# A change to a kernel

A Trainium2 kernel in raw Bass. Each change is traced through the code before it is run; then its result is given, and at the end why.

## The inputs

From the reference program:

~~~python
kernel_name = 'mk_adaln_d2_jaxref_r8_4f40ed'
~~~

The reference program's inputs, by name, type and shape:

~~~text
L0_attn_x: float32 [16, 512, 128]
L0_attn_w_attn: float32 [128, 384]
L0_attn_w_proj: float32 [128, 128]
L0_ffn_W_r: float32 [128, 128]
L0_ffn_W_k: float32 [128, 128]
L0_ffn_W_v: float32 [128, 128]
L0_ffn_mu_r: float32 [128]
L0_ffn_mu_k: float32 [128]
L0_c: float32 [16, 128]
L0_wmod: float32 [128, 768]
L1_attn_Wq: float32 [128, 128]
L1_attn_Wk: float32 [128, 128]
L1_attn_Wv: float32 [128, 128]
L1_attn_Wg: float32 [128, 128]
L1_attn_Wo: float32 [128, 128]
L1_attn_gn_w: float32 [128]
L1_attn_gn_b: float32 [128]
L1_ffn_Wqkv: float32 [384, 128]
L1_ffn_bqkv: float32 [384]
L1_ffn_Wo: float32 [128, 128]
L1_ffn_bo: float32 [128]
L1_ffn_g1: float32 [128]
L1_ffn_be1: float32 [128]
L1_ffn_g2: float32 [128]
L1_ffn_be2: float32 [128]
L1_ffn_Wg: float32 [8, 128]
L1_ffn_W1: float32 [8, 128, 512]
L1_ffn_b1: float32 [8, 512]
L1_ffn_W2: float32 [8, 512, 128]
L1_ffn_b2: float32 [8, 128]
L1_c: float32 [16, 128]
L1_wmod: float32 [128, 768]
~~~

## The kernel

This version passes the check below. Parts that the changes do not touch are left out, as marked.

~~~python
from contextlib import ExitStack
import concourse.bass as bass
from concourse import mybir
F32 = mybir.dt.float32
I32 = mybir.dt.int32
U32 = mybir.dt.uint32
ALU = mybir.AluOpType
ACT = mybir.ActivationFunctionType
AX = mybir.AxisListType
B, T, C = 16, 512, 128
P = 128
TPB = T // P
NT = B * TPB
# ... lines 14 to 21 left out
CAP = B * T + P
# ... lines 23 to 30 left out
def wait(e, sem, value):
    if isinstance(value, int) and value <= 0:
        return
    e.wait_ge(sem, value)
def prologue(nc, A, K):
    with ExitStack() as ctx:
        sb = lambda n, s, d=F32: ctx.enter_context(nc.sbuf_tensor(n, s, d))
        sem = lambda n: ctx.enter_context(nc.semaphore(n))
# ... lines 39 to 64 left out
        def diagonals(e, g, done):
            if g >= 2:
                e.wait_ge(wg_ps, g - 1)
            e.tensor_tensor(diag[:, g % 2, :, :], K.ident[:, :].unsqueeze(1).to_broadcast([P, 4, P]),
                            gates[:, g // 4, 4 * (g % 4):4 * (g % 4) + 4].unsqueeze(2).to_broadcast([P, 4, P]),
                            ALU.mult).then_inc(done, 1)
        with nc.Block() as block:
# ... lines 72 to 162 left out
            def _(v):
# ... lines 164 to 168 left out
                def clamp(out, x, tmp):
                    link(v.scalar_tensor_tensor(out=tmp[0], in0=x, scalar=-1.0, in1=x, op0=ALU.mult, op1=ALU.max))
                    link(v.tensor_scalar(tmp[1], x, 0.0, 2.0, ALU.is_ge, ALU.mult))
                    link(v.tensor_scalar(tmp[0], tmp[0], GATE_MIN, None, ALU.max))
                    link(v.scalar_tensor_tensor(out=out, in0=tmp[1], scalar=-1.0, in1=tmp[0],
                                                op0=ALU.add, op1=ALU.mult))
# ... lines 175 to 203 left out
def finish_stats_vector(v, K, var_ready, std_ready, rstd_ready, part=0, n=slice(0, NT)):
# ... lines 205 to 208 left out
    v.scalar_tensor_tensor(out=K.std[:, n], in0=K.diff[:, n], scalar=P / 4.0, in1=K.diff[:, n],
                           op0=ALU.mult, op1=ALU.mult).then_inc(var_ready, 1)
# ... lines 211 to 217 left out
    v.scalar_tensor_tensor(out=K.nmr[:, n], in0=K.diff[:, n], scalar=-0.5, in1=K.rstd[:, n],
                           op0=ALU.mult, op1=ALU.mult).then_inc(rstd_ready, 1)
# ... lines 220 to 226 left out
def attention(nc, A, K, layer):
# ... lines 228 to 231 left out
    with ExitStack() as ctx:
        sb = lambda n, s, d=F32: ctx.enter_context(nc.sbuf_tensor(f"a{layer}_{n}", s, d))
        sem = lambda n: ctx.enter_context(nc.semaphore(f"a{layer}_{n}"))
# ... lines 235 to 237 left out
        xn = sb("xn", [P, TPB, P])
        hT = sb("hT", [P, TPB * P])
        qk = sb("qk", [P, TPB, 2 * P])
        vv = sb("vv", [P, TPB, H, J])
        kv = sb("kv", [P, 2, H, J, D])
        tt = sb("tt", [P, 2, H, J, D + 1])
        R = sb("R", [P, H, J])
# ... lines 245 to 254 left out
        else:
            ra = sb("ra", [P, 2, 2 * P])
            rb = sb("rb", [P, 2, 2 * P])
            gate = sb("gate", [P, 2 * T])
# ... lines 259 to 275 left out
        proj_ps, x_done, bn_done, x_out = sem("proj_ps"), sem("x_done"), sem("bn_done"), sem("x_out")
# ... lines 277 to 292 left out
        def pe_transpose_x(pe, b):
            for t in range(TPB):
# ... lines 295 to 337 left out
        def vec_qk(v, b, t, start=False):
# ... lines 339 to 346 left out
            else:
                v.wait_ge(v_ready, m + 1)
                wait(v, qk_ready, m - 1)
                v.tensor_tensor(ra[:, t % 2, :], pQ[:, 0:2 * P], K.rope_c[:, t, :], ALU.mult).then_inc(rope_b, 1)
# ... lines 351 to 353 left out
                v.tensor_tensor(rv[:, :, 0, :], pv[:, :, 1, :], sv[:, :, 0, :], ALU.mult).then_inc(rope_b, 1)
                v.tensor_tensor(rv[:, :, 1, :], pv[:, :, 0, :], sv[:, :, 1, :], ALU.mult).then_inc(rope_read, 1)
# ... lines 356 to 361 left out
        def pool_kv(pool, n, t):
# ... lines 363 to 366 left out
            pool.tensor_tensor(kv[:, t % 2, :, :, :], kk.unsqueeze(2).to_broadcast([P, H, J, D]),
                               vv[:, t, :, :].unsqueeze(3).to_broadcast([P, H, J, D]), ALU.mult).then_inc(kv_ready, 1)
# ... lines 369 to 399 left out
        def pe_project(pe, b, t):
            m = 4 * b + t
            pe.wait_ge(yT_ready, m + 1)
            wait(pe, x_done, m)
# ... lines 404 to 426 left out
        def pool_gate(pool, b, t, half):
# ... lines 428 to 431 left out
            pool.tensor_tensor(yT[:, :], yaff[:, :], gate[:, half * T + t * P:half * T + (t + 1) * P],
                               ALU.mult).then_inc(yT_ready, 1)
        def vec_products(v, b, t):
# ... lines 435 to 437 left out
            for c, (h0, h1) in enumerate(heads):
                v.wait_ge(u_done, 3 * n + c + 1)
                v.tensor_tensor(tt[:, t % 2, h0:h1, :, 0:D],
                                pS[c][:, 0:(h1 - h0) * SC].rearrange("p (h j i) -> p h j i", i=D, j=J),
                                q[:, h0:h1, :].unsqueeze(2).to_broadcast([P, h1 - h0, J, D]),
                                ALU.mult).then_inc(t_done, 1)
        def vec_state(v, b, t):
            v.wait_ge(p_done, 3 * b + t + 1)
            wait(v, inter_ps, 3 * b + t)
            v.tensor_tensor(R[:, :, :], pR[:, 0:H * J].rearrange("p (h j) -> p h j", h=H), K.blk[:, :, 0:J],
                            ALU.mult).then_inc(r_ready, 1)
# ... lines 449 to 467 left out
        def act_square(act, b, t):
# ... lines 469 to 471 left out
            act.activation(sq[:, :], nd[:, t % 2, :, :].rearrange("p h j -> p (h j)"), ACT.Square)\
# ... lines 473 to 491 left out
        def vec_y(v, n, t):
            v.wait_ge(rec_done, n + 1)
            wait(v, y_T, n)
            v.tensor_tensor(y[:, :].rearrange("p (h j) -> p h j", h=H), nd[:, t % 2, :, 0:D],
                            rec.unsqueeze(2).to_broadcast([P, H, D]), ALU.mult).then_inc(y_ready, 1)
        def vec_residual(v, b, t):
            m = 4 * b + t
            v.wait_ge(proj_ps, m + 1)
            wait(v, x_done, m)
            x = tile(K.X, m)
            v.tensor_tensor(x, pO[:, 0:P], x, ALU.add).then_inc(x_done, 1)
        def act_gate(act, b, half):
            act.wait_ge(gate_ps, b + 1)
            wait(act, yT_ready, 4 * (b - 1))
            act.activation(gate[:, half * T:(half + 1) * T], pT[:, :], ACT.Silu).then_inc(gate_ready, 1)
# ... lines 507 to 509 left out
        def pe_batch(pe, b, last=False, first=False):
            for t in range(TPB):
# ... lines 512 to 530 left out
        def act_batch(act, b, half, last=False, more=True):
            for t in range(TPB):
# ... lines 533 to 553 left out
        def vec_batch(v, b, last=False):
            for t in range(TPB):
# ... lines 556 to 578 left out
        def pool_batch(pool, b, half, last=False):
            for t in range(TPB):
# ... lines 581 to 588 left out
        with nc.Block() as block:
            @block.tensor
            def _(pe):
                pe_transpose_x(pe, 0)
                for t in range(TPB):
# ... lines 594 to 611 left out
            def _(act):
                finish_stats_scalar(act, K, var_ready, std_ready, rstd_ready)
                act.wait_ge(ones_set, 1)
                for t in range(TPB):
                    act_normalise(act, 0, t)
                act_modulate(act, 0)
                for t in range(TPB):
                    act_qkv(act, 0, t, start=True)
                for t in range(TPB):
# ... lines 621 to 639 left out
            def _(v):
                v.memset(vv[:, :, :, :], 1.0).then_inc(ones_set, 1)
                finish_stats_vector(v, K, var_ready, std_ready, rstd_ready)
                for t in range(TPB):
                    vec_qk(v, 0, t, start=True)
                vec_batch(v, 0)
                with v.Fori(1, B - 1) as b:
                    vec_batch(v, b)
                vec_batch(v, B - 1, last=True)
                vec_sum(v, B - 1, 3)
                if layer == 1:
                    vec_var(v, NT - 1)
                vec_residual(v, B - 1, 1)
                if layer == 0:
                    vec_den(v, NT - 1, 3)
                vec_rec(v, NT - 1)
                vec_y(v, NT - 1, 3)
                for t in (2, 3):
                    vec_residual(v, B - 1, t)
                v.wait_ge(x_done, NT)
                if layer == 1:
                    v.wait_ge(x_back, 4 * 16)
                    for n in range(8):
                        tile_stats(v, K, K.X, n, bn_done)
                    v.wait_ge(bn_done, 8)
                    finish_stats_vector(v, K, var_ready, std_ready, rstd_ready, 1, slice(0, 8))
                if layer == 0:
                    for n in range(NT - 4, NT):
                        tile_stats(v, K, K.X, n, bn_done)
            @block.gpsimd
            def _(pool):
                if layer == 1:
                    pool.tensor_tensor(K.gw[:, :], K.rows[:, 2, :], K.tab[:, 2, :], ALU.mult).then_inc(gw_ready, 1)
                    for t in range(3):
                        pool_rope(pool, 0, t)
                pool_kv(pool, 0, 0)
                pool_batch(pool, 0, 0)
                with pool.Fori(0, B // 2 - 1) as i:
                    pool_batch(pool, 2 * i + 1, 1)
                    pool_batch(pool, 2 * i + 2, 0)
                pool_batch(pool, B - 1, 1, last=True)
                if layer == 1:
                    for t in (1, 2, 3):
                        pool_gate(pool, B - 1, t, 1)
            @block.sync
            def _(sp):
                if layer == 0:
                    row = lambda v: v.rearrange("(a n) -> a n", a=1)
                    sp.dma_start(K.rope_c[:, :, :], A["k_rope_c"].rearrange("(t p) n -> p t n", p=P)).then_inc(tab_in, 16)
                    sp.dma_start(K.rope_s[:, :, :], A["k_rope_s"].rearrange("(t p) n -> p t n", p=P)).then_inc(tab_in, 16)
                    sp.dma_start(K.mask[:, :], A["k_mask"]).then_inc(tab_in, 16)
                    for i, v in enumerate(("g1", "be1", "g2", "be2")):
                        sp.dma_start(K.rows[:, i, :], row(A["L1_ffn_" + v]).to_broadcast([P, P])).then_inc(tab_in, 16)
                    sp.dma_start(K.w1[:, :, 0:DF], A["L1_ffn_W1"].rearrange("e d f -> d e f")).then_inc(tab_in, 16)
                    sp.dma_start(K.w2[:, :, :, :], A["L1_ffn_W2"].rearrange("e (c p) f -> p e c f", p=P)).then_inc(tab_in, 16)
                    sp.dma_start(K.w1[:, :, DF + FC:], A["L1_ffn_b2"].rearrange("(a e) f -> a e f", a=1)
                                 .to_broadcast([P, E, P])).then_inc(tab_in, 16)
                    sp.wait_ge(tab_in, 10 * 16)
                if layer == 1:
                    by_batch = A["xs"].rearrange("(t p b) f -> b p t f", p=P, t=TPB)
                    by_group = A["xs"].rearrange("(g n p) f -> g p n f", p=P, n=4)
                    with sp.Fori(0, B - 1) as b:
                        sp.wait_ge(x_done, 4 * b + 4)
                        sp.dma_start(by_batch[ds(b, 1), :, :, :].rearrange("o p t f -> (o p) t f"),
                                     K.X[:, ds(4 * b, 4), :]).then_inc(x_out, 16)
                    for t in range(TPB):
                        sp.wait_ge(x_done, 4 * (B - 1) + t + 1)
                        sp.dma_start(by_batch[B - 1, :, t, :], K.X[:, 4 * (B - 1) + t, :]).then_inc(x_out, 16)
                        if t == 0:
                            sp.wait_ge(x_out, 16 * B)
                            for g in range(4):
                                sp.dma_start(K.X[:, 4 * g:4 * g + 4, :], by_group[g]).then_inc(x_back, 16)
                    sp.wait_ge(x_out, 16 * (B + 3))
                    sp.wait_ge(x_back, 4 * 16)
                    sp.wait_ge(gw_ready, 1)
def token_shift_ffn(nc, A, K):
    with ExitStack() as ctx:
        sb = lambda n, s, d=F32: ctx.enter_context(nc.sbuf_tensor(f"f_{n}", s, d))
        sem = lambda n: ctx.enter_context(nc.semaphore(f"f_{n}"))
        pb = lambda n: [ctx.enter_context(nc.psum_tensor(f"f_{n}{i}", [P, 512], F32)) for i in range(2)]
# ... lines 720 to 731 stand in the diff
        router_ps, router_done = sem("router_ps"), sem("router_done")
        prep_in, prep_set, rows_ps, rows_ready, prep_ps, prep_done = (
            sem("prep_in"), sem("prep_set"), sem("rows_ps"), sem("rows_ready"), sem("prep_ps"), sem("prep_done"))
        cols_ps = (pK[1], pR[1])
        b1_ps, wgc_ps, c8_ps = pV[0][:, 0:E * FC], pV[0][:, 32:32 + E], pV[0][:, 40:40 + E]
        bias_ps = [pV[0][:, 48 + E * i:48 + E * i + E] for i in range(3)]
        wo_ps, router_o = pV[0][:, P:2 * P], pV[1][:, 0:E]
        def act_normalise(act, b):
            for t in range(TPB):
                wait(act, xn_T, 4 * b - 3 + t)
                act.activation(xn[:, t, :], K.X[:, ds(4 * b + t, 1), :].rearrange("p a f -> p (a f)"), ACT.Identity,
                               bias=K.nmr[:, ds(4 * b + t, 1)], scale=K.rstd[:, ds(4 * b + t, 1)]).then_inc(xn_ready, 1)
        def act_h(act, b, p):
            act.wait_ge(xn_T, 4 * b + 4)
            wait(act, xr_ready, b - 1)
            act.activation(h[:, p, 1:T + 1], pT[p][:, :], ACT.Identity, bias=K.mod[:, SB0, ds(b, 1)],
                           scale=K.mod[:, CB0, ds(b, 1)]).then_inc(h_ready, 1)
        def pe_h(pe, b, p):
            for t in range(TPB):
                pe.wait_ge(xn_ready, 4 * b + t + 1)
                if t == 0:
                    wait(pe, h_ready, b - 1)
                pe.transpose(pT[p][:, t * P:(t + 1) * P], xn[:, t, :], K.ident[:, :]).then_inc(xn_T, 1)
        def pool_diff(pool, b, p):
            pool.wait_ge(h_ready, b + 1)
            wait(pool, xr_ready, b - 1)
            pool.tensor_tensor(d[:, p, :], h[:, p, 1:T + 1], h[:, p, 0:T], ALU.subtract).then_inc(d_ready, 1)
        def vec_mix(v, b, p):
            v.wait_ge(d_ready, b + 1)
            wait(v, k_ps, b - 1)
            v.scalar_tensor_tensor(out=xk[:, p, :], in0=d[:, p, :], scalar=K.cols[:, MU_K:MU_K + 1],
                                   in1=h[:, p, 0:T], op0=ALU.mult, op1=ALU.add).then_inc(xk_ready, 1)
            wait(v, r_ps, b - 1)
            v.scalar_tensor_tensor(out=xr[:, p, :], in0=d[:, p, :], scalar=K.cols[:, MU_R:MU_R + 1],
                                   in1=h[:, p, 0:T], op0=ALU.mult, op1=ALU.add).then_inc(xr_ready, 1)
        def pe_kr(pe, b, p):
            pe.wait_ge(xk_ready, b + 1)
            wait(pe, kr_ready, b - 1)
            pe.matmul(pK[p][:, :], K.W[:, W_KT, :], xk[:, p, :], start=True, stop=True).then_inc(k_ps, 1)
            pe.wait_ge(xr_ready, b + 1)
            wait(pe, sg_ready, b - 1)
            for t in range(TPB):
                mm = pe.matmul(pR[p][:, t * P:(t + 1) * P], xr[:, p, t * P:(t + 1) * P], K.W[:, W_RT, :],
                               start=True, stop=True)
            mm.then_inc(r_ps, 1)
# ... lines 777 to 810 stand in the diff
                at = 32 * (e % 4)
                pe.matmul(pV[e // 4][at:at + 32, :], be1[:, 0:32], K.w1[:, e, 0:DF], start=True, stop=True,
                               skip_group_check=True)
            pe.transpose(cols_ps[0][:, 0:P], K.bo[:, :], K.ident[:, :]).then_inc(rows_ps, 1)
        def vec_rows(v):
            v.wait_ge(rows_ps, 1)
            for k in range(2):
                v.tensor_copy(b1_rows[:, k, :], pV[k][:, :]).then_inc(rows_ready, 1)
            v.tensor_copy(bo_col[:, :], cols_ps[0][:, 0:E]).then_inc(rows_ready, 1)
        def pe_columns(pe):
            pe.wait_ge(rows_ready, 3)
            for k in range(2):
                for c in range(FC):
                    pe.transpose(cols_ps[k][:, c * P:(c + 1) * P], b1_rows[:, k, c * P:(c + 1) * P], K.ident[:, :])
            pe.wait_ge(prep_in, 2 * 16)
            pe.transpose(b1_ps, b1_raw[:, :], K.ident[0:E * FC, 0:E * FC])
            pe.matmul(wgc_ps, mean[:, :], wg1[:, :], start=True, stop=True)
            pe.matmul(c8_ps, be1[:, :], K.wg8[:, :], start=True, stop=True)
            pe.transpose(wo_ps, K.W[:, W_FO, :], K.ident[:, :])
            for i, w in enumerate((W_FQ, W_FK, W_FV)):
                mm = pe.matmul(bias_ps[i], K.W[:, w, :], bo_col[:, :], start=True, stop=True)
            mm.then_inc(prep_ps, 1)
        def vec_columns(v):
            v.wait_ge(prep_ps, 1)
            b1 = K.w1[:, :, DF:DF + FC]
            v.tensor_copy(b1, b1_ps.rearrange("p (e c) -> p e c", c=FC)).then_inc(prep_done, 1)
            v.tensor_copy(K.wv[:, P:], wgc_ps).then_inc(prep_done, 1)
            v.tensor_copy(wo_t[:, :], wo_ps).then_inc(prep_done, 1)
            v.tensor_copy(K.c8[:, :], c8_ps).then_inc(prep_done, 1)
            for i, to in enumerate((BQ, BK)):
                v.tensor_tensor(K.cols[:, to:to + 1], K.cols[:, to:to + 1], bias_ps[i][:, 0:1], ALU.subtract).then_inc(prep_done, 1)
            v.tensor_scalar(K.cols[:, BVO:BVO + 1], bias_ps[2][:, 0:1], -1.0, None, ALU.mult).then_inc(prep_done, 1)
            v.wait_ge(prep_done, 7)
            for k in range(2):
                v.tensor_tensor(b1[:, 4 * k:4 * k + 4, :],
                                cols_ps[k][:, :].rearrange("p (c g r) -> p g c r", c=FC, r=32)[:, :, :, 0],
                                b1[:, 4 * k:4 * k + 4, :], ALU.add).then_inc(prep_done, 1)
        def pe_router(pe):
            pe.wait_ge(prep_done, 9)
            pe.matmul(router_o, wo_t[:, :], K.wv[:, P:], start=True, stop=True).then_inc(router_ps, 1)
        def vec_router(v):
            v.tensor_copy(K.wv[:, 0:P], K.W[:, W_FV, :]).then_inc(router_done, 1)
            v.tensor_copy(K.wo[:, 0:P], K.W[:, W_FO, :]).then_inc(router_done, 1)
            v.wait_ge(router_ps, 1)
            v.tensor_copy(K.wo[:, P:], router_o).then_inc(router_done, 1)
        def there(b):
            return not isinstance(b, int) or 0 <= b < B
        def pe_step(pe, s, p):
            if there(s - 1):
                pe_v(pe, s - 1, 1 - p)
            if there(s):
                pe_kr(pe, s, p)
            if there(s + 2):
                pe_h(pe, s + 2, p)
            if isinstance(s, int) and s == 1:
                pe.wait_ge(router_done, 3)
        def act_step(act, s, p):
            if there(s):
                act_kr(act, s, p)
                act_square(act, s, p)
                act_sigmoid(act, s, p)
            if there(s + 2):
                act_h(act, s + 2, p)
            if there(s + 3):
                act_normalise(act, s + 3)
        def vec_step(v, s, p):
            if there(s + 1):
                vec_mix(v, s + 1, 1 - p)
            if there(s - 1):
                vec_gate(v, s - 1, 1 - p)
            if there(s - 2):
                vec_stats(v, s - 2)
# ... lines 883 to 888 stand in the diff
            step(e, 0, 0)
            if between:
                between(e)
            step(e, 1, 1)
            with e.Fori(1, B // 2 - 2) as i:
                step(e, 2 * i, 0)
                step(e, 2 * i + 1, 1)
            for s in range(B - 4, B + 1):
                step(e, s, s % 2)
        with nc.Block() as block:
            @block.tensor
            def _(pe):
                pe_rows(pe)
                pe_h(pe, 0, 0)
                pe_columns(pe)
                pe_h(pe, 1, 1)
                run(pe, pe_step, between=pe_router)
            @block.scalar
            def _(act):
                finish_stats_scalar(act, K, var_ready, std_ready, rstd_ready)
                act_normalise(act, 0)
                act_h(act, 0, 0)
                act_normalise(act, 1)
                act_h(act, 1, 1)
                act_normalise(act, 2)
                run(act, act_step)
            @block.vector
            def _(v):
                v.memset(h[:, :, 0:1], 0.0).then_inc(col_zero, 1)
                finish_stats_vector(v, K, var_ready, std_ready, rstd_ready)
                vec_rows(v)
                vec_mix(v, 0, 0)
                vec_columns(v)
                run(v, vec_step, between=vec_router)
                v.wait_ge(x_done, B)
                vec_stats(v, B - 1)
            @block.gpsimd
            def _(pool):
                pool.tensor_copy(be1[:, :], K.cols[:, BE1:BE1 + 1].to_broadcast([P, P])).then_inc(prep_set, 1)
                pool.tensor_scalar(wg1[:, :], K.wg8[:, :], K.cols[:, G1:G1 + 1], None, ALU.mult).then_inc(prep_set, 1)
                b2 = K.w1[:, :, DF + FC:]
                pool.wait_ge(rstd_ready, 2)
                pool.tensor_tensor(b2, b2, K.rows[:, 1, :].unsqueeze(1).to_broadcast([P, E, P]), ALU.add).then_inc(b2_done, 1)
                pool.tensor_tensor(K.tab[:, 0, :], K.tab[:, 0, :], K.bo[:, :], ALU.add).then_inc(b2_done, 1)
                pool.wait_ge(col_zero, 1)
                pool_diff(pool, 0, 0)
                run(pool, pool_step)
            @block.sync
            def _(sp):
                sp.dma_start(mean[:, :], A["k_mean"]).then_inc(prep_in, 16)
                sp.dma_start(b1_raw[:, :], A["L1_ffn_b1"].rearrange("e (c p) -> (e c) p", p=P)).then_inc(prep_in, 16)
                sp.wait_ge(prep_in, 2 * 16)
def attend_and_route(nc, A, K, slot_row, expert):
    G = NT // 4
    UG, RG, VG = 7, 6, 5
    with ExitStack() as ctx:
        sb = lambda n, s, d=F32: ctx.enter_context(nc.sbuf_tensor(f"m_{n}", s, d))
        sem = lambda n: ctx.enter_context(nc.semaphore(f"m_{n}"))
        pb = lambda n: ctx.enter_context(nc.psum_tensor(f"m_{n}", [P, 512], F32))
        pT, pq, pk, pS, pO = (pb(n) for n in ("pT", "pq", "pk", "pS", "pO"))
        rows_ps = ctx.enter_context(nc.psum_tensor("m_rows_ps", [P, 3 * 512], F32))
        four = lambda at: rows_ps[:, at:at + 4 * PE_].rearrange("p (t f) -> p t f", f=PE_)
        pv, pU = four(512 - 3 * PE_), four(1024 - PE_)
        pos, sums = rows_ps[:, 0:8 * E].rearrange("p (e n) -> p e n", e=E), rows_ps[:, 8 * E:9 * E]
        rc, lg, first = pS[:, 0:16], pS[:, 64:64 + 8 * E].rearrange("p (n e) -> p n e", e=E), pS[:, 128:136]
        half = lambda r: slice(8 * (r % 2), 8 * (r % 2) + 8)
        xn = sb("xn", [P, 4, P])
        U, S = sb("U", [P, 4 * UG, P]), sb("S", [P, 4 * RG, ROW])
        hT, qT = sb("hT", [P, 4 * P]), sb("qT", [P, 2, 4 * P])
        kc, kx = sb("kc", [P, 2, 4 * P]), K.kx
        v_ = sb("v", [P, VG, 4, PE_])
        sm, ex, pn = (sb(n, [P, 16, 32]) for n in ("sm", "ex", "pn"))
        mx, sm_sum = sb("mx", [P, 16]), sb("sum", [P, 16])
        mask = sb("mask", [2, P + 32], mybir.dt.bfloat16)
        pc, ax = sb("pc", [P, 2, 16, 32]), K.ax
        oT = sb("oT", [P, 4 * P])
        x_in = [sem(f"x_in{g}") for g in range(G)]
        stats, var_ready, std_ready, rstd_ready = sem("stats"), sem("var"), sem("std"), sem("rstd")
        xn_ready, h1_ready, h_ready = sem("xn_ready"), sem("h1_ready"), sem("h_ready")
        h_T, hT_ready, q_ps, k_ps, v_ps = sem("h_T"), sem("hT_ready"), sem("q_ps"), sem("k_ps"), sem("v_ps")
# ... lines 969 to 974 left out
        before, ones, steps = (sb(n, [P, P]) for n in ("before", "ones", "steps"))
# ... lines 976 to 1010 left out
        def vec_x_stats(v, part, n):
# ... lines 1012 to 1015 left out
            v.scalar_tensor_tensor(out=K.std[:, n], in0=K.diff[:, n], scalar=P / 4.0, in1=K.diff[:, n],
                                   op0=ALU.mult, op1=ALU.mult).then_inc(var_ready, 1)
# ... lines 1018 to 1022 left out
            v.scalar_tensor_tensor(out=K.nmr[:, n], in0=K.diff[:, n], scalar=-0.5, in1=K.rstd[:, n],
                                   op0=ALU.mult, op1=ALU.mult).then_inc(rstd_ready, 1)
# ... lines 1025 to 1029 left out
        def pool_scale(pool, g):
# ... lines 1031 to 1033 left out
            pool.tensor_tensor(U[:, held(g), :], xn[:, :, :], over(K.tab[:, 1, :]), ALU.mult).then_inc(h1_ready, 1)
# ... lines 1035 to 1048 left out
        def act_hT(act, g):
            act.wait_ge(h_T, g + 1)
            wait(act, v_ps, g)
# ... lines 1052 to 1058 left out
        def pe_v(pe, g):
# ... lines 1060 to 1065 left out
            mm.then_inc(v_ps, 1)
# ... lines 1067 to 1081 left out
        def act_v(act, g):
            act.wait_ge(v_ps, g + 1)
# ... lines 1084 to 1124 left out
        def vec_probs(v, g):
            v.wait_ge(rc_ready, g + 1)
            wait(v, pc_ready, g)
            v.tensor_tensor(pn[:, :, :], ex[:, :, :], rc.unsqueeze(2).to_broadcast([P, 16, 32]),
                            ALU.mult).then_inc(pn_ready, 1)
# ... lines 1130 to 1193 left out
        def vec_choose(v, link, r):
# ... lines 1195 to 1199 left out
            v.scalar_tensor_tensor(out=S[:, pair(r), MR], in0=umv[:, half(r), 0], scalar=-1.0, in1=S[:, pair(r), RS],
                                   op0=ALU.mult, op1=ALU.mult).then_inc(mr_done, 1)
            link(v.tensor_tensor(lg, raw[:, half(r), :], by_e(S[:, pair(r), RS]), ALU.mult))
# ... lines 1203 to 1205 left out
            link(v.tensor_tensor(lg, lg, ties, ALU.mult))
            link(v.tensor_reduce(first, lg, AX.X, ALU.max))
            link(v.tensor_tensor(hot[:, :, 1:9].rearrange("p e n -> p n e"), ties, by_e(first), ALU.is_equal))
            v.tensor_tensor_scan(upto[:, :, :].rearrange("p e n -> p (e n)"), reset[:, :, :].rearrange("p e n -> p (e n)"),
                                 hot[:, :, :].rearrange("p e n -> p (e n)"), 0.0, ALU.mult, ALU.add).then_inc(hot_ready, 1)
# ... lines 1211 to 1217 left out
        def vec_dest(v, link, r):
            v.wait_ge(pos_ps, r + 1)
            wait(v, hot_ready, r + 1)
            v.tensor_tensor(pick[:, :, :], pos.rearrange("p e n -> p n e"), hot[:, :, 1:9].rearrange("p e n -> p n e"), ALU.mult)\
# ... lines 1222 to 1248 left out
        def there(g):
            return 0 <= g < G
# ... lines 1251 to 1336 left out
        def run(e, step, before={}):
# ... lines 1338 to 1341 left out
        with nc.Block() as block:
# ... lines 1343 to 1384 left out
            def _(v):
# ... lines 1386 to 1400 left out
                def before_step(k):
                    x_stats(k)
                    if k == -4:
                        v.tensor_tensor(gb[:, :], K.rows[:, 3, :], K.tab[:, 2, :], ALU.mult).then_inc(gate_done, 1)
# ... lines 1405 to 1409 left out
                def after_step(k):
# ... lines 1411 to 1414 left out
                    v.memset(pad[:, TO:TO + 1], float(B * T)).then_inc(pads_ready, 1)
# ... lines 1416 to 1420 left out
                link(v.scalar_tensor_tensor(out=count_, in0=caps[:, :], scalar=-float(P), in1=filled,
                                            op0=ALU.mult, op1=ALU.add))
# ... lines 1423 to 1425 left out
                link(v.tensor_tensor_scan(ends, ones[:, 0:E], fill, 0.0, ALU.mult, ALU.add))
                link(v.tensor_scalar(spare, fill, -1.0, float(CAP), ALU.mult, ALU.add))
# ... lines 1428 to 1432 left out
                link(v.tensor_tensor(beyond, beyond, spare.unsqueeze(1).to_broadcast([P, SLOTS, E]),
                                     ALU.mult))
# ... lines 1435 to 1443 left out
def run_experts(nc, A, K, slot_row, expert, out):
    ROWS = 20
    with ExitStack() as ctx:
        sb = lambda n, s, d=F32: ctx.enter_context(nc.sbuf_tensor(f"x_{n}", s, d))
        sem = lambda n: ctx.enter_context(nc.semaphore(f"x_{n}"))
# ... lines 1449 to 1497 left out
        def vec_yg(v, j):
            v.wait_ge(yn_ready, j + 1)
            wait(v, u_ready, j - 3)
            v.tensor_tensor(yb[:, j % 4, :], yn[:, j % 6, :], K.rows[:, 0, :], ALU.mult).then_inc(yg_ready, 1)
# ... lines 1502 to 1559 left out
        def vec_tm(v, j):
# ... lines 1561 to 1564 left out
            v.scalar_tensor_tensor(out=tm[:, j % 2, :], in0=u[:, j % 8, :], scalar=mv[:, r % 2, s, 0:1],
                                   in1=yl[:, j % ROWS, GO:], op0=ALU.subtract, op1=ALU.mult).then_inc(tm_ready, 1)
        def vec_o(v, j):
# ... lines 1568 to 1572 left out
            v.scalar_tensor_tensor(out=o[:, s, :], in0=tm[:, j % 2, :], scalar=rs[:, r % 2, s:s + 1],
                                   in1=yl[:, j % ROWS, XO:GO], op0=ALU.mult, op1=ALU.add).then_inc(o_ready, 1)
# ... lines 1575 to 1579 left out
        def pool_scatter(pool, j):
            pool.wait_ge(o_ready, j + 1)
            pool.wait_ge(place_ready, j // 4 + 1)
            pool.indirect_dma_start(out=token_rows, out_offset=bass.IndirectOffsetOnAxis(ap=place[:, j:j + 1], axis=0),
                                    in_=o[:, j % 4, :], in_offset=None, bounds_check=B * T - 1, oob_is_err=False)\
# ... lines 1585 to 1657 left out
def constants():
# ... lines 1659 to 1666 left out
    k["k_pad"][:, TO] = B * T
# ... lines 1668 to 1672 left out
    freqs = (np.arange(T, dtype=np.float32)[:, None] * inv[None, :]).astype(np.float32)
# ... lines 1674 to 1677 left out
    t = np.arange(T)[:, None, None]
    up = gam[None, :, None] ** t * D ** -0.5
    down = gam[None, :, None] ** (-t)
    for name, f in (("k_rope_c", cos), ("k_rope_s", sin)):
        q = (f[:, None, :] * up).reshape(T, P)
        kk = (f[:, None, :] * down).reshape(T, P)
# ... lines 1684 to 1687 left out
    k["k_ids"] = (T * (i[:, None] % B) + i[:, None] // B + P // B * np.arange(NT)[None, :]).astype(np.float32)
# ... lines 1689 to 1696 left out
def build(nc, A, out):
    K = Kept()
    with ExitStack() as ctx:
        sb = lambda n, s, d=F32: ctx.enter_context(nc.sbuf_tensor(n, s, d))
        sem = lambda n: ctx.enter_context(nc.semaphore(n))
        K.X = sb("X", [P, NT, P])
# ... lines 1703 to 1713 left out
        with ExitStack() as early:
# ... lines 1715 to 1718 left out
            K.rope_c, K.rope_s = sb2("rope_c", [P, TPB, 2 * P]), sb2("rope_s", [P, TPB, 2 * P])
# ... lines 1720 to 1737 left out
def kernel(**inputs):
# ... lines 1739 to 1750 left out
    A["xs"] = nc.dram_tensor("xs", (B * T, C), F32, kind="Internal").ap()
    A["ys"] = nc.dram_tensor("ys", (E * CAP + (SLOTS - NT) * P, ROW), F32, kind="Internal").ap()
    out = nc.dram_tensor("out_0_dram", (B, T, C), F32, kind="ExternalOutput").ap()
# ... lines 1754 to 1756 left out
~~~

## The check

Each version is built for the chip and then run in the instruction-level simulator with its race detector on. The run must end, and the outputs must be finite and agree with the reference within bounds. A version can fail by a data race, a semaphore race, a deadlock, NaN or inf, wrong values, a read of memory that it has not written, or a refusal by the build. The simulator fills memory that was never written with NaN and refuses most reads of bytes that still belong to an earlier tile. The race detector takes semaphore waits and drains, with what follows from them, as order. Queue order serves between TensorE's matmuls and transposes, except in the row-tile case below; on another engine it does not order a compute instruction's write after an earlier compute instruction's read, whatever the distance. It also counts as data races, when nothing orders them, two engines on one PSUM bank and 32-partition quadrant, reads included; two matmuls from different row tiles of one tiling mode into one bank and quadrant; and two Pool instructions in which different Q7 cores both read or both write the same 16 partitions, the cores being counted from each operand's start partition. A wait on an engine's compute instruction covers its earlier compute instructions. Most reads of SBUF or PSUM bytes last written under another tensor's name are refused, padding included.

## Change 1, to the kernel above

~~~diff
--- before.py
+++ after.py
@@ -720,12 +720,12 @@
         pT, pK, pR, pV = pb("pT"), pb("pK"), pb("pR"), pb("pV")
         xn = sb("xn", [P, TPB, P])
         h = sb("h", [P, 2, T + 1])
-        d, xr, xk, kr, ka, sg, vm = (sb(n, [P, 2, T]) for n in ("d", "xr", "xk", "kr", "ka", "sg", "vm"))
+        d, xr, xk, kr, ka, sg = (sb(n, [P, 2, T]) for n in ("d", "xr", "xk", "kr", "ka", "sg"))
         var_ready, std_ready, rstd_ready = sem("var"), sem("std"), sem("rstd")
         xn_ready, xn_T, h_ready, col_zero = sem("xn_ready"), sem("xn_T"), sem("h_ready"), sem("col_zero")
         d_ready, xr_ready, xk_ready = sem("d_ready"), sem("xr_ready"), sem("xk_ready")
         k_ps, r_ps, v_ps = sem("k_ps"), sem("r_ps"), sem("v_ps")
-        kr_ready, ka_ready, sg_ready, vm_ready = sem("kr_ready"), sem("ka_ready"), sem("sg_ready"), sem("vm_ready")
+        kr_ready, ka_ready, ka_half, sg_ready, vm_ready = sem("kr_ready"), sem("ka_ready"), sem("ka_half"), sem("sg_ready"), sem("vm_ready")
         x_done, bn_done, b2_done = sem("x_done"), sem("bn_done"), sem("b2_done")
         mean, be1, b1_raw, wg1 = sb("mean", [P, P]), sb("be1", [P, P]), sb("b1_raw", [E * FC, P]), sb("wg1", [P, E])
         b1_rows, bo_col, wo_t = sb("b1_rows", [P, 2, DF]), sb("bo_col", [P, E]), sb("wo_t", [P, P])
@@ -777,34 +777,41 @@
         def act_kr(act, b, p):
             act.wait_ge(k_ps, b + 1)
             wait(act, ka_ready, b - 1)
+            wait(act, ka_half, b - 1)
             act.activation(kr[:, p, :], pK[p][:, :], ACT.Relu).then_inc(kr_ready, 1)
         def act_square(act, b, p):
             act.wait_ge(kr_ready, b + 1)
             wait(act, v_ps, b - 1)
-            act.activation(ka[:, p, :], kr[:, p, :], ACT.Square).then_inc(ka_ready, 1)
+            act.activation(ka[:, p, 0:T // 2], kr[:, p, 0:T // 2], ACT.Square).then_inc(ka_ready, 1)
+        def pool_square(pool, b, p):
+            pool.wait_ge(kr_ready, b + 1)
+            wait(pool, v_ps, b - 1)
+            k = kr[:, p, T // 2:]
+            pool.tensor_tensor(ka[:, p, T // 2:], k, k, ALU.mult).then_inc(ka_half, 1)
         def act_sigmoid(act, b, p):
             act.wait_ge(r_ps, b + 1)
             wait(act, vm_ready, b - 1)
             act.activation(sg[:, p, :], pR[p][:, :], ACT.Sigmoid).then_inc(sg_ready, 1)
         def pe_v(pe, b, p):
             pe.wait_ge(ka_ready, b + 1)
-            wait(pe, vm_ready, b - 1)
+            wait(pe, x_done, b - 1)
             for t in range(TPB):
+                if t == TPB // 2:
+                    pe.wait_ge(ka_half, b + 1)
                 mm = pe.matmul(pV[p][:, t * P:(t + 1) * P], ka[:, p, t * P:(t + 1) * P],
                                K.wgate[:, 1, ds(b, 1), :].rearrange("p a f -> p (a f)"), start=True, stop=True)
             mm.then_inc(v_ps, 1)
         def vec_gate(v, b, p):
             v.wait_ge(v_ps, b + 1)
             v.wait_ge(sg_ready, b + 1)
-            wait(v, x_done, b)
-            v.tensor_tensor(vm[:, p, :], pV[p][:, :], sg[:, p, :], ALU.mult).then_inc(vm_ready, 1)
+            v.tensor_tensor(pV[p][:, :], pV[p][:, :], sg[:, p, :], ALU.mult).then_inc(vm_ready, 1)
         def vec_stats(v, b):
             for t in range(TPB):
                 tile_stats(v, K, K.X, 4 * b + t, bn_done)
         def vec_residual(v, b, p):
             v.wait_ge(vm_ready, b + 1)
             x = K.X[:, ds(4 * b, 4), :].rearrange("p a f -> p (a f)")
-            v.tensor_tensor(x, vm[:, p, :], x, ALU.add).then_inc(x_done, 1)
+            v.tensor_tensor(x, pV[p][:, :], x, ALU.add).then_inc(x_done, 1)
         def pe_rows(pe):
             pe.wait_ge(prep_set, 2)
             for e in range(E):
@@ -883,6 +890,8 @@
             if there(s - 1):
                 vec_residual(v, s - 1, 1 - p)
         def pool_step(pool, s, p):
+            if there(s):
+                pool_square(pool, s, p)
             if there(s + 1):
                 pool_diff(pool, s + 1, 1 - p)
         def run(e, step, between=None):
~~~

### Trace

1. The hunks, in order.
 - Allocation: SBUF buffer `vm` [P, 2, T] is dropped and semaphore `ka_half` is added.
 - `act_kr` gains `wait(act, ka_half, b - 1)`.
 - `act_square` shrinks to columns 0:256 of `ka[:, p]`.
 - New `pool_square` writes columns 256:512 from `kr`, incrementing `ka_half`.
 - `pe_v` waits on `x_done, b - 1` instead of `vm_ready, b - 1`, and on `ka_half, b + 1` at t == 2.
 - `vec_gate` loses `wait(v, x_done, b)` and writes its product in place into `pV[p]`.
 - `vec_residual` reads `pV[p]` instead of `vm`.
 - `pool_step` runs `pool_square(s)` before `pool_diff(s + 1)`.

2. Legality and first writers. `pool_square` has SBUF operands only (`kr`, `ka`), so the Trainium skill's ban on GpSimd touching PSUM is not met. Both operands start at partition 0, so each Q7 core keeps to its own 16 partitions. `vec_gate` has one PSUM input (`pV[p]`) and one SBUF input (`sg`), with an fp32 PSUM output; `vec_residual` has one PSUM and one SBUF input. Both are legal for VectorE. `ka[:, p, 256:]` is written by Pool and read by PE at t = 2, 3, after `pe.wait_ge(ka_half, b + 1)`. `kr` is written by `act_kr` before `pool.wait_ge(kr_ready, b + 1)` passes. SBUF use falls by 4 KiB per partition.

3. Is `kr[p]` overwritten too early? At b = 2, `act_kr` waits `ka_ready` >= 1 and `ka_half` >= 1, so ScalarE and Pool have both finished with batch 0 in slot 0. At b = 15 both waits are for 14, which covers batch 13 in slot 1. Closed by the added `wait(act, ka_half, b - 1)`.

4. Is `ka[p]` overwritten too early? `act_square(2)` and `pool_square(2)` each wait `v_ps` >= 1, so `pe_v(0)` is complete. `pe_v(0)` itself waited on both `ka_ready` 1 and `ka_half` 1, so the earlier writes to each half are ordered as well. The halves do not overlap.

5. Is `pV[p]` reused safely? `pe_v(2)` waits `x_done` >= 1, hence `vec_residual(0)`, which waited `vm_ready` >= 1, hence `vec_gate(0)`. For b = 15, `x_done` >= 14 covers batch 13 in the same bank. PE writing bank `pV[1]` meanwhile leaves VectorE in `pV[0]`, a different bank. The preparation users are closed too: `pe.wait_ge(prep_done, 9)` in `pe_router` precedes `pe_v(0)`, and `pe.wait_ge(router_done, 3)` at the end of step 1 precedes `pe_v(1)` on `pV[1]`. Between `vec_gate(b)` writing `pV[p]` and `vec_residual(b)` reading it stands `v.wait_ge(vm_ready, b + 1)`.

6. Can Pool's new wait close a cycle? At the start, `pool_diff(0)` precedes `run`, so `vec_mix(0)` proceeds, then `pe_kr(0)`, `act_kr(0)`, `pool_square(0)`, `pool_diff(1)` and `vec_mix(1)`. `pe_kr(0)` needs no part of batch 1's mix. In a middle step s, `pool_square(s)` needs `pe_kr(s)`, which needs `vec_mix(s)` from vector step s - 1 and `pool_diff(s)` from Pool step s - 1. `pe_v(s - 1)` needs `vec_residual(s - 3)`, in vector step s - 2. Every edge goes to an earlier step or earlier in the same one. At s = 16, `there(16)` is false, and Pool does nothing. The counts reach 16 for `ka_half`, `ka_ready` and `x_done`. No deadlock shows, and each semaphore has a single incrementing engine.

7. What else did the removed `wait(v, x_done, b)` order? The old `vm[p]` reuse needed only `x_done` >= b - 1, yet the wait asked for b. In `vec_step(s)`, the sequence is `vec_mix(s + 1)`, `vec_gate(s - 1)`, `vec_stats(s - 2)`, then `vec_residual(s - 1)`. The old gate for s - 1 waited `x_done` >= s - 1, meaning that `vec_residual(s - 2)` had completed. Directly afterwards `vec_stats(s - 2)` reads the tiles `4 * b + t` of `K.X` that this residual wrote. So the old wait also stood between the residual's write and the statistics' read.

8. Does another wait replace it? At s = 2, `vec_residual(0)` is the last instruction of step 1 and writes `K.X[:, 0:4, :]`. Step 2 then has these vector waits before `vec_stats(0)`:
 - `vec_mix(3)`: `d_ready` >= 4, `k_ps` >= 2, `r_ps` >= 2.
 - `vec_gate(1)`: `v_ps` >= 2, `sg_ready` >= 2.
 
 `v_ps` 2 comes from `pe_v(1)`, whose `wait(pe, x_done, 0)` is skipped by the helper. `sg_ready` 2 comes from `act_sigmoid(1)`, whose `vm_ready` wait is also skipped. `d_ready` 4 comes from `pool_diff(3)`, after `pool_square(2)`; that leads to `pe_kr(2)` and `vec_mix(2)`, which precedes the residual in step 1. None waits for `x_done` >= 1.

9. Could an indirect route through a later vector instruction cover it? The only vector instructions after `vec_residual(0)` and before `vec_stats(0)` are the two of `vec_mix(3)` and `vec_gate(1)`. Their increments are `xk_ready` 4, `xr_ready` 4 and `vm_ready` 2. Nothing awaited before `vec_stats(0)` needs these: `v_ps` 2 is issued on PE before `pe_kr(3)`, and `vm_ready` 2 is first needed by `act_sigmoid(3)`. In a middle step, s = 8, `v_ps` 8 reaches `pe_v(7)` and `x_done` >= 6, which is `vec_residual(5)`; `vec_stats(6)` needs `x_done` >= 7. The new PE wait is one short of the old vector wait at every step. At s = 16, `vec_stats(14)` needs 15, while `pe_v(15)` gives 14.

10. Does VectorE queue order suffice? The Trainium skill says that the DRAIN after a Vector op does not make a same-engine read-after-write safe and that a semaphore is needed, although it measured one intervening op as removing the stale read. The detector's order is semaphore waits and drains, with queue order granted to TensorE. The body of `tile_stats` is left out, but its arguments are `v, K, K.X, n, bn_done`, with no `x_done`. A wait on `bn_done` reaches earlier statistics, `vec_stats(s - 3)`, which precede the residual; the first statistics read in a step cannot be ordered by its own result. The final `vec_stats(B - 1)` still has `v.wait_ge(x_done, B)`.

11. Weighing. Pool's half square, the bank reuse and the in-place product are all ordered. The fault is the dropped vector wait: from step 2 on, `vec_stats(s - 2)` reads `K.X` that `vec_residual(s - 2)` wrote on the same engine, with nothing awaited between. It is there on every schedule. Three intervening vector instructions would probably leave the values right, so the expected first failure is the detector's report of a data race on `K.X`.

Verdict before the run: it fails with a data race (chance of passing: 10 in 100).

### Result

The version failed with a data race.

~~~text
RaceCondition: Single-core race (core 0)
READ(X) without proper synchronization with prior op WRITE(X) which is DVE instruction #811, but this READ is only synchronized with DVE instructions through #810.
Prior Instruction I-3005 : DVE TensorTensor wait:S[f_vm_ready]>=1 out=[dt.float32@X_set:[[8192, 128], [1, 512]]] in=[dt.float32@f_pV0_set:[[512, 128], [1, 512]], dt.float32@X_set:[[8192, 128], [1, 512]]] op=AluOpType.add  update:S[f_x_done]++1
Current Instruction I-3023 : DVE BNStats out=[dt.float32@bn_set:R[DVE_tmp_3038][[384, 128], [1, 6]]] in=[dt.float32@X_set:R[DVE_tmp_3032][[8192, 128], [1, 128]]]  update:S[f_bn_done]++1
~~~

## Trying a fix

Step 11, resting on steps 7 to 9, found this fault: DVE #811 (I-3005) is `vec_residual(0)` writing `X`; I-3023, a BNStats, is `vec_stats(0)` reading it, ordered only through #810. The deleted `wait(v, x_done, b)` must return to `vec_gate`.

~~~diff
--- before.py
+++ after.py
@@ -805,4 +805,5 @@
             v.wait_ge(v_ps, b + 1)
             v.wait_ge(sg_ready, b + 1)
+            wait(v, x_done, b)
             v.tensor_tensor(pV[p][:, :], pV[p][:, :], sg[:, p, :], ALU.mult).then_inc(vm_ready, 1)
         def vec_stats(v, b):
~~~

In step s the gate of s - 1 waits for `x_done` >= s - 1, which includes `vec_residual(s - 2)`, before `vec_stats(s - 2)` reads. That residual lies one vector step earlier, so no cycle arises; at s = 16 the count is 15, and `vec_stats(15)` keeps its wait for 16. The Pool half square and in-place product stay. The remaining risk is a hidden race or a semaphore race on `ka_half`, though it follows the pattern of `d_ready`. Chance of passing: 90 in 100.

The patched version passed the check.

The run confirms that the pair is ordered and that nothing hidden behind it fails the check; it was not run on a chip. The patch cures the race with a real wait. As before the change, `vec_gate(b)` waits for `vec_residual(b - 1)`, which the product itself does not need. A wait for `x_done` >= b + 1 at the head of `vec_stats`, untried, would hold the statistics and what follows them in the queue, but not the product of the gate before them. The Pool half and in-place product stay, neither tested alone.

## Why change 1 failed

The deciding rule is the check's: outside TensorE, queue order alone does not order two compute instructions of one engine on the same bytes when one of them writes. The Trainium skill's VectorE page agrees that a same-engine read-after-write needs a semaphore. Before the change, `wait(v, x_done, b)` in `vec_gate` supplied it, besides guarding `vm`.

On a chip, that page measured one intervening DVE op as removing the stale read, and three stand here, so harm is unlikely; not run.

The trace in hindsight. The forecast before the first run was right, by the real cause. Steps 7 to 9 decided it: the dropped wait's second duty, then the search for a substitute at s = 2, 8 and 16, whose counts recompute correctly.

Two slips. Step 8 says that the helper skips the `x_done` wait of `pe_v(1)`; that call stands in the first `Fori` trip, where b is no Python int, so the wait is emitted with value 0 and passes at once, which orders nothing either. Step 9: "`vm_ready` 2 is first needed by `act_sigmoid(3)`". `vec_residual(1)` in vector step 2 already waits for `vm_ready` >= 2. It comes after `vec_stats(0)`, so the conclusion holds.

Step 10 rested on the left-out body of `tile_stats`; the message shows its BNStats without an `x_done` wait. The pass of the patched version settles, for the simulator, the doubts of steps 2 to 6: Pool's half square, bank reuse, the in-place product and deadlock.

To carry over. When a buffer goes and its reuse wait goes with it, list every later instruction that the wait also ordered, and check that a wait that remains, on the same engine or through another, reaches the count that each of them needs.
